# A change to a kernel

A Trainium2 kernel in raw Bass. Each change is traced through the code before it is run; then its result is given, and at the end why.

## The inputs

From the reference program:

~~~python
kernel_name = 'mk_recurrent_d1_jaxref_r2_ae2d22'
~~~

The reference program's inputs, by name, type and shape:

~~~text
L0_attn_x: float32 [4, 1024, 1024]
L0_attn_wq: float32 [1024, 1024]
L0_attn_wk: float32 [256, 1024]
L0_attn_wv: float32 [256, 1024]
L0_attn_wo: float32 [1024, 1024]
L0_ffn_in_gamma: float32 [1024]
L0_ffn_in_beta: float32 [1024]
L0_ffn_agg_w: float32 [1024, 1024]
L0_ffn_agg_b: float32 [1024]
L0_ffn_pn_gamma: float32 [1024]
L0_ffn_pn_beta: float32 [1024]
L0_ffn_d1_w: float32 [1024, 4096]
L0_ffn_d1_b: float32 [4096]
L0_ffn_d2_w: float32 [4096, 1024]
L0_ffn_d2_b: float32 [1024]
L0_ffn_bc_w: float32 [1024, 1024]
L0_ffn_bc_b: float32 [1024]
L0_ffn_gate_w: float32 [1024, 1024]
L0_ffn_gate_b: float32 [1024]
L0_ffn_out_gamma: float32 [1024]
L0_ffn_out_beta: float32 [1024]
~~~

## The kernel

This version passes the check below. Parts that the changes do not touch are left out, as marked.

~~~python
from contextlib import ExitStack
import numpy as np
import concourse.bass as bass
from concourse import mybir
F32 = mybir.dt.float32
F32R = mybir.dt.float32r
BF16 = mybir.dt.bfloat16
ALU = mybir.AluOpType
ACT = mybir.ActivationFunctionType
AX = mybir.AxisListType
P = 128
B, T, D = 4, 1024, 1024
H, KV, HD = 32, 8, 32
# ... lines 14 to 18 left out
HALF = T // 2
EO = HD // 2
PAIRS = H // 8
GROUPS = B * KV
# ... lines 23 to 97 left out
SQUARE = 32
SPREAD = HALF // SQUARE
A0 = 6
def build_kernel(nc, x, wqT, wkT, wvT, woT, in_g, in_b, agg_w, agg_b, pn_g, pn_b, d1_w, d1_b, d2_w, d2_b,
# ... lines 102 to 107 left out
    v_d = dram("v_scratch", (GROUPS, P, NT, HD), F32)
    y_d = dram("y_scratch", (1 + GROUPS, P, T), F32)
# ... lines 110 to 133 left out
def project_phase(nc, x, wqT, wkT, wvT, in_g, in_b, rope_c, rope_s, xt_d, q_d, k_d, v_d,
# ... lines 135 to 139 left out
    with ExitStack() as ctx:
        def sb(name, shape, dt):
            return ctx.enter_context(nc.sbuf_tensor(name, shape, dt))
        def ps(name, shape, dt):
            return ctx.enter_context(nc.psum_tensor(name, shape, dt))
        def sem(name):
            return ctx.enter_context(nc.semaphore(name))
# ... lines 147 to 316 left out
        def _(dve):
            for w, v in ((r_out, 1), (xt_out[0], 1), (xt_out[1], 1), (v_out, 1), (r2_done, 1),
                         (mul_done, 2), (vo_done, 2)):
                dve.sem_inc(w, v)
            def statistics(m):
# ... lines 322 to 327 left out
                dve.sem_inc(issue, 1)
# ... lines 329 to 333 left out
            def normalise(m):
                dve.wait_ge(rstd_done, m + 1)
                for t in range(4):
                    nc.vector.tensor_scalar(xin[:, t, :], xin[:, t, :], mv[:, t, 0:1], rstd[:, t:t + 1],
                                            ALU.subtract, ALU.mult).then_inc(xn_done, 1)
# ... lines 339 to 342 left out
            def last_tokens():
# ... lines 344 to 349 left out
                for k, eps in enumerate((EPS_X, EPS_F)):
# ... lines 351 to 356 left out
                    link(nc.vector.tensor_scalar(xl, xl, lmv[:, 0:1], lrs, ALU.subtract, ALU.mult))
                dve.wait_ge(gb_in, 32)
                link(nc.vector.tensor_tensor(xl, xl, gl, ALU.mult))
                nc.vector.tensor_tensor(xl, xl, bl, ALU.add).then_inc(xl_done, 1)
            statistics(0)
            normalise(0)
# ... lines 363 to 369 left out
            def turn(b, final):
                for half in range(2):
                    n = 2 * b + half
                    tok = slice(half * HALF, (half + 1) * HALF)
                    for q in range(NP):
                        if q == 1 and not (final and half):
                            normalise(n + 1)
# ... lines 377 to 381 left out
                        for o, e, s in ((0, 0, 0), (1, 0, 1), (2, 1, 1), (3, 1, 0)):
                            last = nc.vector.tensor_tensor(rt[:, o, :], bank[:, e, :], cs[:, s, tok], ALU.mult)
# ... lines 384 to 394 left out
                    for t in range(4):
                        for k in x_tiles(NP + t, final and half):
                            rest_x(n + 1, 1 - half, k)
            with dve.Fori(0, B - 1) as b:
                turn(b, False)
            turn(B - 1, True)
        @block.tensor
        def _(pe):
            def transpose_x(m, k, first=False):
                if k == 0:
                    pe.wait_ge(xn_done, 4 * m + 4)
                if not (first and k < 2):
                    pe.wait_ge(x2_done, KT * m + k - 1)
                for t in range(4):
                    last = nc.tensor.transpose(tr[k % 2][:, t * P:(t + 1) * P], xin[:, t, k * P:(k + 1) * P], ident[:])
                last.then_inc(tr_done, 1)
            def product(out, lhs, rhs):
                parts = [(0, 0), (0, 1), (1, 0)]
                for k in range(KT):
                    for a, c in parts:
                        last = nc.tensor.matmul(out, lhs[a](k), rhs[c](k), start=(k == 0 and (a, c) == (0, 0)),
                                                stop=(k == KT - 1 and (a, c) == (1, 0)))
                return last
            ws = (w1, w2)
            pe.wait_ge(const_ready, 8)
            for k in range(KT):
                transpose_x(0, k, first=True)
            pe.wait_ge(w2_done, KT)
            def turn(b, final):
                for half in range(2):
                    n = 2 * b + half
                    xs = [lambda k, p=p: xt[p][half][:, k, :] for p in range(2)]
                    pe.wait_ge(x2_done, KT * n + KT)
                    for q in range(NP):
                        bank = eo[(half + q) % 2]
                        pe.wait_ge(mul_done, NP * n + q + 1)
                        for e in range(2):
                            c0 = q * 256 + e * P
                            last = product(bank[:, e, :], [lambda k, w=w: w[:, k, c0:c0 + P] for w in ws], xs)
                            if e == 1:
                                last.then_inc(pair_done, 1)
                            for k in x_tiles(q, final and half)[e:e + 1]:
                                transpose_x(n + 1, k)
                        if q == 3 and final and half:
                            pe.wait_ge(xl_done, 1)
                            for k in range(KT):
                                last = nc.tensor.transpose(tr[0][:, k * B:(k + 1) * B], xl[:, k * P:(k + 1) * P], ident[0:B, 0:B])
                            last.then_inc(xlt_full, 1)
                    for t in range(4):
                        pe.wait_ge(vo_done, 4 * n + t + 1)
                        last = product(pv[t % 2][:, 0:KV * HD],
                                       [lambda k, p=p: xt[p][half][:, k, t * P:(t + 1) * P] for p in range(2)],
                                       [lambda k, w=w: w[:, k, QK + 256:WN] for w in ws])
                        last.then_inc(v_done, 1)
                        for k in x_tiles(NP + t, final and half):
                            transpose_x(n + 1, k)
            with pe.Fori(0, B - 1) as b:
                turn(b, False)
            turn(B - 1, True)
X_TR = [[], [], [0, 1], [2, 3], [4, 5], [6], [7], [], []]
def x_tiles(step, last_block):
    return [] if last_block else X_TR[step]
def attention_phase(nc, agg_w, agg_b, pn_g, pn_b, d1_w, d1_b, d2_w, d2_b, bc_b, pick,
                    q_d, k_d, v_d, y_d, ident, ident16, mask_q, mask_k, mhalf, bcast, xlt,
                    gate_w, xt_d, wch, xa, qs0, ks):
    QR = 3 * HD
    with ExitStack() as ctx:
        def sb(name, shape, dt):
            return ctx.enter_context(nc.sbuf_tensor(name, shape, dt))
        def ps(name, shape, dt):
            return ctx.enter_context(nc.psum_tensor(name, shape, dt))
        def sem(name):
            return ctx.enter_context(nc.semaphore(name))
        qs = [qs0, sb("qs1", [QR + 1, 2, REP, HALF], F32R)]
        vs = [sb(f"vs{i}", [P, NT, HD], F32) for i in range(2)]
        pr = [sb(f"pr{i}", [P, REP, PROB_W[i]], F32) for i in range(2)]
        acc = sb("acc", [P, REP, HALF], F32)
        acc0 = sb("acc0", [P, REP, HALF - P], F32)
        ones = sb("ones", [P, HD], F32)
        mx = [sb(f"mx{i}", [P, 2, REP, 4], F32) for i in range(2)]
# ... lines 475 to 481 stand in the diff
        hpre = sb("hpre", [P, KT, B], F32)
        b1c = sb("b1c", [P, KT], F32)
        t_in = sb("t_in", [P, KT, 32], F32)
        h_in = sb("h_in", [P, KT, 32], F32)
        th32 = sb("th", [P, KT, 32], F32)
        th = th32[:, :, 0:B]
        cen = sb("cen", [P, KT, B], F32)
        sq = sb("sq", [P, KT, B], F32)
        s1 = sb("s1", [P, B], F32)
        s2 = sb("s2", [P, B], F32)
        ve = sb("f_ve", [P, B], F32)
        rs = sb("f_rs", [P, B], F32)
        onesd = sb("onesd", [P, P], F32)
        fvec = sb("fvec", [P, 4, KT], F32)
        fbias = sb("fbias", [P, HALF], F32)
        picks = pr[0][:, 0, 0:2 * B * P]
        mxp = [ps(f"mxp{i}", [P, 2 * HALF], F32) for i in range(2)]
        stp = [ps(f"stp{i}", [P, HALF], F32) for i in range(2)]
        yp = ps("yp", [P, HALF], F32)
        trp = ps("trp", [P, 512], F32)
        k_in = [sem(f"a_k_in{i}") for i in range(2)]
        q0_in = [sem(f"a_q0_in{i}") for i in range(2)]
        q1_in = [sem(f"a_q1_in{i}") for i in range(2)]
        v_in = [sem(f"a_v_in{i}") for i in range(2)]
# ... lines 506 to 512 stand in the diff
        pick_done, bcast_done = sem("a_pick"), sem("a_bcast")
        st_done, act_done, add_done, add0_done = sem("a_st"), sem("a_act"), sem("a_add"), sem("a_add0")
        mx_done, mx_free = sem("a_mx"), sem("a_mx_free")
        pv_done, ys_done = sem("a_pv"), sem("a_ys")
        tr_full, tr_free = sem("a_tr_full"), sem("a_tr_free")
        hp_done, h_done, t_done = sem("a_hp"), sem("a_h"), sem("a_t")
        ln_sum, ln_rs = sem("a_ln_sum"), sem("a_ln_rs")
        sq_done = sem("a_sq")
        x0_in = sem("a_x0_in")
        link_s = sem("a_link")
        block = ctx.enter_context(nc.Block())
        TR0 = 7
        TR_STEP = NT * TRN + 2
        def trb(s, c, par):
            return TR0 + s * TR_STEP + (2 * c + par) * TRN
        uses = [{"fa": 0, ("mt", 1): 1, "fb": 2, "ft": 3, ("ss", 1): 4, ("ss", 0): 5, ("mt", 0): 6},
                {"fa": 0, ("mt", 1): 1, "fb": 2, "ft": 3, ("ss", 1): 4, "l0": 5, ("ss", 0): 6, "l1": 7, ("mt", 0): 8},
                {"fa": 0, ("mt", 1): 1, "fb": 2, "ft": 3, ("ss", 1): 4, ("ss", 0): 5, "ga": 6, "gb": 7}]
        def turns(engine, turn):
            for s in range(STEPS):
                with engine.Fori(0, CH - 1) as c:
                    for par in range(2):
                        turn(s, c, par, uses[0])
                for par in range(2):
                    if s < STEPS - 1:
                        turn(s, CH - 1, par, uses[par])
                    else:
                        turn(s, CH - 1, par, uses[2 * par], 2 - par)
        def products(e, n):
            return NPV * n + PV_ORDER.index(e) + 2
        LAST = trb(STEPS - 1, CH - 1, 1) + len(uses[2])
        @block.sync
        def _(sp):
            def load_v(par, m):
                sp.dma_start(vs[par][:], v_d[bass.ds(m, 1)].rearrange("a p t d -> (a p) t d")).then_inc(v_in[par], 16)
            def load_w(burst, src):
                for kh in range(2):
                    sp.dma_start(wch[burst][:, 2 * kh:2 * kh + 2, :], src(kh * 512 + burst * 256)
                                 .rearrange("(k p) n -> p k n", p=P)).then_inc(w_in[burst], 16)
            def whole(w):
                return lambda r: w[r:r + 256, :]
            def d1_chunk(c):
                return lambda r: d1_w[r:r + 256, bass.ds(c * D, D)]
            def d2_chunk(c):
                return lambda r: d2_w[bass.ds(c * D + r, 256), :]
            def load_q(half, par, blk):
                done = (q0_in, q1_in)[half][par]
                for p0, part in ((0, 0), (HD, 0), (2 * HD, 1)):
                    sp.dma_start(f32(qs[par][p0:p0 + HD, half, :, :]),
                                 q_d[bass.ds(blk, 1), part].rearrange("a e (f g) t -> (a e f) g t", g=2 * REP)
                                 [:, par * REP:(par + 1) * REP, half * HALF:(half + 1) * HALF]).then_inc(done, 16)
            def load_k(par, m):
                for p0, np_, part in ((0, 2 * HD, slice(0, 2)), (2 * HD, HD, slice(0, 1))):
                    sp.dma_start(f32(ks[par][p0:p0 + np_]), k_d[bass.ds(m // KV, 1), part]
                                 .rearrange("a r e (f g) t -> (a r e f) g t", g=KV)[:, bass.ds(m % KV, 1), :]
                                 .rearrange("p g t -> p (g t)")).then_inc(k_in[par], 16)
            def move_mt(half, par):
                sp.dma_start(f32(qs[par][QR:QR + 1, half, :, :]).rearrange("a h t -> a (h t)"),
                             f32(mt[half][:])).then_inc(m_in[2 * half + par], 16)
            def store_y(half, slot):
                sp.dma_start(y_d[bass.ds(slot, 1), :, half * HALF:(half + 1) * HALF]
                             .rearrange("a p t -> (a p) t"), ys[half][:]).then_inc(y_out[half], 16)
            load_w(0, whole(agg_w))
            load_w(1, whole(agg_w))
            for r, v in enumerate((agg_b, pn_g, pn_b, d2_b)):
                sp.dma_start(fvec[:, r, :], v).then_inc(c_in, 16)
            sp.dma_start(b1c[:], d1_b[0]).then_inc(b1_in, 16)
            load_v(0, 0)
            sp.wait_ge(init, 1)
            for nb in range(2):
                for r in range(B):
                    sp.dma_start(fbias[64 * nb + r:64 * nb + r + 1, :], bc_b[:, nb * HALF:(nb + 1) * HALF]).then_inc(c_in, 16)
            sp.wait_ge(tr_full, 3)
            load_w(0, whole(d1_w[:, 0:D]))
            sp.wait_ge(tr_full, 4)
            load_w(1, whole(d1_w[:, 0:D]))
            sp.wait_ge(tr_free, 3)
            move_mt(0, 0)
            load_q(0, 1, 0)
            def turn(s, c, par, use, left=3):
                it = s * CH + c
                n = it * 2 + par
                nxt = 1 - par
                tb = trb(s, c, par)
                if left > 1:
                    sp.wait_ge(st_done, NST * n + 1)
                    load_k(nxt, n + 1)
                    load_q(1, nxt, it + par)
                    sp.wait_ge(pv_done, products((1, 7), n))
                    load_v(nxt, n + 1)
                sp.wait_ge(tr_free, tb + use[("mt", 1)] + 2)
                move_mt(1, par)
                cn = (c + par) % CH
                cw = (cn + CH * ((it + 1) // (STEPS * CH))) % (CH + 1)
                sp.wait_ge(tr_full, tb + use["fa"] + 1)
                load_w(0, d2_chunk(c) if par == 0 else d1_chunk(cw))
                if left > 2:
                    sp.wait_ge(st_done, NST * n + HALF_ST + 1)
                    load_q(0, par, it + 1)
                sp.wait_ge(tr_full, tb + use["fb"] + 1)
                load_w(1, d2_chunk(c) if par == 0 else d1_chunk(cw))
                if par == 1 and left > 1:
                    sp.wait_ge(hp_done, it + 1)
                    sp.dma_start(b1c[:], d1_b[bass.ds(cn, 1)].rearrange("a p k -> (a p) k")).then_inc(b1_in, 16)
                if left == 1:
                    sp.wait_ge(tr_full, tb + use[("ss", 0)] + 1)
                    sp.dma_start(picks, pick).then_inc(c_in, 16)
                    sp.wait_ge(tr_full, tb + use["ga"] + 1)
                    load_w(0, whole(gate_w))
                sp.wait_ge(yn_done, 2 * n + 3)
                store_y(1, n)
                if left == 1:
                    sp.wait_ge(tr_full, tb + use["gb"] + 1)
                    load_w(1, whole(gate_w))
                if left > 1:
                    sp.wait_ge(tr_free, tb + use[("mt", 0)] + 2)
                    move_mt(0, nxt)
                sp.wait_ge(yn_done, 2 * n + 4)
                store_y(0, n + 1)
            turns(sp, turn)
            sp.wait_ge(yn_done, 2 * GROUPS + 3)
            store_y(1, GROUPS)
            for half in range(2):
                sp.wait_ge(y_out[half], 16 * (GROUPS + half) + 1)
            for par in range(2):
                sp.wait_ge(v_in[par], 16 * (GROUPS // 2))
                sp.wait_ge(w_in[par], 32 * (GROUPS + 3))
                sp.wait_ge(k_in[par], 32 * (GROUPS // 2))
                sp.wait_ge(q0_in[par], 48 * (GROUPS // 2))
                sp.wait_ge(q1_in[par], 48 * (GROUPS // 2))
            sp.wait_ge(b1_in, 16 * (GROUPS // 2))
        @block.gpsimd
        def _(pool):
            nc.gpsimd.memset(fbias[:], 0.0).then_inc(init, 1)
            for t in (t_in, h_in, th32):
                nc.gpsimd.memset(t[:], 0.0).then_inc(init, 1)
            nc.gpsimd.memset(onesd[:], 1.0 / D).then_inc(init, 1)
            for i in range(2):
                pool.wait_ge(init, 5 + i)
                nc.gpsimd.memset(f32(ks[i][QR:QR + 1, :]), -1.0).then_inc(init, 1)
            pool.wait_ge(init, 7)
            nc.gpsimd.memset(vs[1][:], 1.0).then_inc(init, 1)
            nc.gpsimd.memset(ones[:], 1.0).then_inc(init, 1)
            nc.gpsimd.memset(acc[:], 1.0).then_inc(init_p, 1)
            nc.gpsimd.memset(pr[1][:, :, PROB_W[1] - 768:], 1.0).then_inc(init_p, 1)
            def ln_pool(k, tu):
                pool.wait_ge(tr_free, tu + 2)
                nc.gpsimd.tensor_tensor(rs[:], ve[:], mhalf[:], ALU.pow).then_inc(ln_rs, 1)
                nc.gpsimd.tensor_tensor(th, th, fvec[:, 3, :].unsqueeze(2).to_broadcast([P, KT, B]), ALU.add)
                pool.wait_ge(ln_rs, 3 * k + 1)
                nc.gpsimd.tensor_tensor(cen[:], cen[:], rs[:].unsqueeze(1).to_broadcast([P, KT, B]),
                                        ALU.mult).then_inc(ln_rs, 1)
                pool.wait_ge(ln_rs, 3 * k + 2)
                nc.gpsimd.tensor_tensor(cen[:], cen[:], fvec[:, 1, :].unsqueeze(2).to_broadcast([P, KT, B]),
                                        ALU.mult).then_inc(ln_rs, 1)
# ... lines 668 to 677 stand in the diff
                    pool.wait_ge(act_done, NST * n + LAST_UNIT[(1, j)] + 1 - NST + A0)
                    pool.wait_ge(add_done, NADD * n + k + 1)
                    nc.gpsimd.tensor_tensor(acc[:, :, c0:HALF], acc[:, :, c0:HALF], pr[1][:, :, at:at + HALF - c0],
                                            ALU.add).then_inc(add_done, 1)
            def turn(s, c, par, use, left=3):
                n = (s * CH + c) * 2 + par
                tb = trb(s, c, par)
                late_additions(n)
                pool.wait_ge(tr_full, tb)
                for j in (1, 2, 3):
                    at, c0 = prob_piece(0, j)
                    if j > 1:
                        pool.wait_ge(add0_done, 3 * n + j - 1)
                    pool.wait_ge(act_done, NST * n + LAST_UNIT[(0, j)] + 1 + A0)
                    other = pr[0][:, :, P:HALF] if j == 1 else acc0[:, :, c0 - P:HALF - P]
                    nc.gpsimd.tensor_tensor(acc0[:, :, c0 - P:HALF - P], other, pr[0][:, :, at:at + HALF - c0],
                                            ALU.add).then_inc(add0_done, 1)
                for j in (1, 2, 3, 4):
                    at = prob_piece(1, j)[0]
                    if j == 1:
                        pool.wait_ge(tr_full, tb + use[("ss", 1)] + 1)
                    else:
                        pool.wait_ge(add_done, NADD * n + 3 + j)
# ... lines 701 to 710 stand in the diff
            pool.wait_ge(init_p, 3)
# ... lines 712 to 718 stand in the diff
            def copy_burst(tu):
                act.wait_ge(tr_full, tu + 1)
                nc.scalar.activation(fsb[:], trp[:], ACT.Copy).then_inc(tr_free, 1)
            def max_rows(half, tu):
                act.wait_ge(tr_full, tu + 1)
                nc.scalar.activation(mt[half][:], trp[0:REP * 4, 0:P], ACT.Copy).then_inc(tr_free, 1)
            def copy_y(half, k, pieces):
                act.wait_ge(pv_done, pieces)
                act.wait_ge(y_out[half], 16 * k + 1)
                nc.scalar.activation(ys[half][:], yp[:], ACT.Copy).then_inc(ys_done, 1)
            def squares(tu):
                act.wait_ge(tr_free, tu + 2)
                nc.scalar.activation(sq[:], cen[:], ACT.Square).then_inc(sq_done, 1)
            max_rows(0, 1)
            copy_burst(2)
            squares(5)
            def turn(s, c, par, use, left=3):
                it = s * CH + c
                n = it * 2 + par
                tb = trb(s, c, par)
                for u, (half, j, i) in enumerate(ST):
                    act.wait_ge(st_done, NST * n + u + 2)
                    if u == 0:
                        act.wait_ge(tr_full, tb)
                    if u == HALF_ST:
                        act.wait_ge(pv_done, NPV * n + 1)
                        act.wait_ge(add_done, NADD * n + 1)
                    if u == LAST_UNIT[(1, 4)] + 1:
                        act.wait_ge(tr_full, tb + use[("ss", 1)] + 1)
                    at, c0 = prob_piece(half, j)
                    at += i * P - half * HALF - c0
                    nc.scalar.activation(pr[half][:, :, at:at + P], stp[u % 2][:].rearrange("p (h t) -> p h t", h=REP),
                                         ACT.Exp, scale=SCALE).then_inc(act_done, 1)
                    for e in ACT_PLAN[u]:
                        if e[0] == "fc":
                            copy_burst(tb + use["fa"])
                        elif e[0] == "cy":
                            copy_y(e[1], n, products((1, 7) if e[1] else (0, 3), n))
                        elif e[0] == "gc":
                            if "ga" in use:
                                copy_burst(tb + use["ga"])
                        elif e[0] == "mt":
                            if e not in use:
                                continue
                            if e[1] == 0:
                                act.wait_ge(m_in[par], (it + 1) * 16)
                            elif par == 1:
                                act.wait_ge(m_in[2], (it + 1) * 16)
                            else:
                                act.wait_ge(st_done, n * NST + 1)
                            max_rows(e[1], tb + use[e])
                        elif e[0] == "lc" and "l0" in use:
                            squares(tb + use["l0"])
                        elif e[0] == "ge" and par == 0:
                            act.wait_ge(hp_done, it + 1)
                            nc.scalar.activation(h_in[:, :, 0:B], hpre[:], ACT.Gelu).then_inc(h_done, 1)
            turns(act, turn)
            copy_y(1, GROUPS, products((1, 7), GROUPS))
        @block.vector
        def _(dve):
            links = {"n": 0}
            def link(ins, base):
                links["n"] += 1
                ins.then_inc(link_s, 1)
                dve.wait_ge(link_s, base + links["n"])
            def bc(ap, n):
                return ap.unsqueeze(2).to_broadcast([ap.shape[0], ap.shape[1], n])
            def rows(ap):
                return ap.unsqueeze(1).to_broadcast([P, KT, B])
            def layernorm_sum():
                nc.vector.tensor_reduce(s1[:], th.rearrange("p k r -> p r k"), AX.X, ALU.add).then_inc(ln_sum, 1)
            def layernorm_centre(tu):
                dve.wait_ge(tr_full, tu + 1)
                nc.vector.tensor_tensor(cen[:], th, rows(trp[:, 0:B]), ALU.subtract).then_inc(tr_free, 1)
            def layernorm_squares(k):
                dve.wait_ge(sq_done, k + 1)
                nc.vector.tensor_reduce(s2[:], sq[:].rearrange("p k r -> p r k"), AX.X, ALU.add).then_inc(ln_sum, 1)
            def layernorm_var(tu):
                dve.wait_ge(tr_full, tu + 1)
# ... lines 798 to 810 stand in the diff
                dve.sem_inc(issue_v, 1)
                w, step = (i + 1) * P, 2 * HALF // per
                c0 = P if i == 4 else 0
                for hh in range(per):
                    last = nc.vector.tensor_tensor_reduce(
                        out=bcast[:, k % 2, hh * step:hh * step + w], in0=mxp[k % 2][:, hh * step + c0:hh * step + c0 + w], in1=mask_q[:, T - w:T],
                        scale=1.0, scalar=3 * NEG, op0=ALU.add, op1=ALU.max, accum_out=mx[par][:, i // 4, h + hh, i % 4:i % 4 + 1])
                last.then_inc(mx_free, 1)
            def add_burst(tu):
                dve.wait_ge(tr_full, tu + 1)
                nc.vector.tensor_tensor(fsb[:], trp[:], fsb[:], ALU.add).then_inc(tr_free, 1)
            def four(ap):
                return ap.rearrange("p (n c) r -> p n c r", n=2)
            def chunk_out(tu, into, base, addend):
                dve.wait_ge(tr_full, tu + 1)
                v = trp[:].rearrange("p (c n k r) -> p n c r k", c=4, n=2, k=2)
                link(nc.vector.tensor_tensor(four(fr[:]), v[:, :, :, 0:B, 0], four(addend), ALU.add), base)
                return nc.vector.tensor_tensor(four(into), v[:, :, :, 0:B, 1], four(fr[:]), ALU.add)
            for w, v in ((st_done, 1), (pv_done, 1), (add_done, 1), (ys_done, 1), (k_in[0], 32), (q0_in[0], 48), (q1_in[0], 48), (tr_free, 2), (tr_full, 1), (act_done, A0),
                         (y_out[0], 1), (y_out[1], 1), (yn_done, 2)):
                dve.sem_inc(w, v)
            dve.wait_ge(init, 5)
            nc.vector.tensor_copy(t_in[:, :, 0:B], xlt[:]).then_inc(t_done, 1)
            steps = {8: 1, 10: 2, 12: 3, 14: 4}
            for k in range(MX_LATE + 1):
                step = steps.get(k)
                if step == 1:
                    add_burst(3)
                elif step == 2:
                    dve.wait_ge(c_in, 16 * 12)
                    chunk_out(4, th, 0, bc(fvec[:, 0, :], B)).then_inc(tr_free, 1)
                    dve.wait_ge(tr_free, 6)
                    layernorm_sum()
                elif step == 3:
                    layernorm_centre(5)
                    layernorm_squares(0)
                elif step == 4:
                    layernorm_var(6)
                if k < MX_LATE:
                    row_max(k, k, 0)
            BASE = links["n"]
            def turn(s, c, par, use, left=3):
                it = s * CH + c
                base = it * LINKS_TURN + s * LINKS_STEP + BASE
                if par == 0:
                    links["n"] = 0
                n = it * 2 + par
                tb = trb(s, c, par)
                for slot in PLAN:
                    for e in slot:
                        if e[0] == "mx":
                            ahead = e[1] < MX_LATE
                            if ahead and left == 1:
                                continue
                            row_max(e[1], (n + ahead) * NMX + e[1], 1 - par if ahead else par)
                        elif e[0] == "rc":
                            reciprocals(e[1], n, tb + use[("ss", e[1])])
                        elif e[0] == "fs":
                            add_burst(tb + use["fb"])
                        elif e[0] == "ft":
                            tu = tb + use["ft"]
                            if par == 0:
                                dve.wait_ge(b1_in, (it + 1) * 16)
                                chunk_out(tu, hpre[:], base, bc(b1c[:], B)).then_inc(tr_free, 1)
                                dve.wait_ge(tr_free, tu + 2)
                                dve.sem_inc(hp_done, 1)
                            else:
                                chunk_out(tu, th, base, th).then_inc(tr_free, 1)
                                dve.wait_ge(tr_free, tu + 2)
                                if left == 1:
                                    dve.sem_inc(t_done, 1)
                        elif e[0] == "pk" and left == 1:
                            dve.wait_ge(pick_done, e[1] + 1)
                            nc.vector.tensor_copy(bcast[:, e[1], :], mxp[e[1] % 2][:]).then_inc(bcast_done, 1)
                        elif e[0] == "gs" and "gb" in use:
                            add_burst(tb + use["gb"])
                            dve.wait_ge(tr_free, tb + use["gb"] + 2)
                            nc.vector.tensor_tensor(fsb[:], fsb[:], fbias[:], ALU.add).then_inc(t_done, 1)
                        elif e[0] == "ls" and "l0" in use:
                            layernorm_sum()
# ... lines 891 to 899 left out
            reciprocals(1, GROUPS, LAST)
        @block.tensor
        def _(pe):
# ... lines 903 to 919 left out
            def scores(u, count, par):
# ... lines 921 to 925 left out
                if i == j:
                    last = nc.tensor.matmul(bank, ident16[:], mask_k[:].unsqueeze(1).to_broadcast([P, REP, P]),
# ... lines 928 to 935 left out
            def prob_sums(half, tu):
                fill(tu)
                pieces = [(acc, 0, HALF)] if half == 1 else [(pr[0], 0, P), (acc0, P, HALF)]
                for src, c0, c1 in pieces:
                    for h in range(REP):
                        last = nc.tensor.matmul(trp[h * HD:(h + 1) * HD, c0:c1], ones[:], src[:, h, 0:c1 - c0],
                                                start=True, stop=True)
                last.then_inc(tr_full, 1)
            def last_sums(tu):
                fill(tu)
                for j in (4, 5, 6, 7):
                    at, c0 = prob_piece(1, j)
                    for h in range(REP):
                        src = acc[:, h, :] if j == 4 else pr[1][:, h, at:at + HALF - c0]
                        last = nc.tensor.matmul(trp[h * HD:(h + 1) * HD, c0:HALF], ones[:], src,
                                                start=(j == 4), stop=(j == 7))
                last.then_inc(tr_full, 1)
            def fill(tu):
                pe.wait_ge(tr_free, tu + 1)
            def max_transpose(half, tu, par):
                fill(tu)
                nc.tensor.transpose(trp[0:REP * 4, 0:P], mx[par][:, half, :, :].rearrange("p h i -> p (h i)"),
                                    ident[:]).then_inc(tr_full, 1)
            def burst(which, tu, src, calls, parts=(0, 1)):
                if parts[0] == 0:
                    fill(tu)
                    pe.wait_ge(w_in[which], calls)
                for kk in parts:
                    for nb in range(2):
                        for kh in range(2):
                            r = 32 * (2 * nb + kh)
                            last = nc.tensor.matmul(trp[r:r + 32, :], src[:, kh * 4 + which * 2 + kk, :],
# ... lines 968 to 971 left out
            def burst_transpose(tu):
                fill(tu)
                for cc in range(4):
                    last = nc.tensor.transpose(trp[:, cc * P:(cc + 1) * P], fsb[:, cc * P:(cc + 1) * P], ident[:])
                last.then_inc(tr_full, 1)
            def mean(tu, v, count):
                fill(tu)
                pe.wait_ge(ln_sum, count)
                nc.tensor.matmul(trp[:, 0:B], onesd[:], v[:], start=True, stop=True).then_inc(tr_full, 1)
# ... lines 981 to 1004 left out
            def turn(s, c, par, use, left=3):
# ... lines 1006 to 1008 left out
                for u in range(NST):
# ... lines 1010 to 1014 left out
                    for e in PLAN[u]:
                        if e[0] == "pv":
# ... lines 1017 to 1022 left out
                            if j == 0:
                                pe.wait_ge(ys_done, 2 * n + half + 2)
# ... lines 1025 to 1043 left out
                        elif e[0] == "ga" and "ga" in use:
                            pe.wait_ge(t_done, STEPS + 2)
                            burst(0, tb + use["ga"], th32, (GROUPS + 2) * 32)
                        elif e[0] == "gb" and "gb" in use:
                            burst(1, tb + use["gb"], th32, (GROUPS + 2) * 32)
                        elif e[0] == "pk" and left == 1:
                            b = e[1]
                            if b == 0:
                                pe.wait_ge(mx_free, GROUPS * NMX)
# ... lines 1053 to 1081 left out
            pe.wait_ge(act_done, GROUPS * NST + A0)
            values(1, 6, 1)
            values(1, 7, 1)
            pe.wait_ge(add_done, NADD * GROUPS + 1)
# ... lines 1086 to 1088 left out
def output_phase(nc, x, woT, gate_b, out_g, out_b, xt_d, y_d, mhalf, bcast, wch, xa, ya, o2_last, out):
    TILES = B * NT
    with ExitStack() as ctx:
        def sb(name, shape, dt):
            return ctx.enter_context(nc.sbuf_tensor(name, shape, dt))
        def ps(name, shape, dt):
            return ctx.enter_context(nc.psum_tensor(name, shape, dt))
        def sem(name):
            return ctx.enter_context(nc.semaphore(name))
# ... lines 1098 to 1147 left out
        def _(pool):
            def load_xa(nn):
                pool.sem_inc(issue, 1)
# ... lines 1151 to 1153 left out
            def load_ya(nn):
                pool.sem_inc(issue, 1)
# ... lines 1156 to 1190 left out
        def _(dve):
            for w, v in ((out_done[0], 1), (out_done[1], 1), (o_free, 2)):
                dve.sem_inc(w, v)
# ... lines 1194 to 1202 left out
            with dve.Fori(0, TILES // 2) as m:
                for par in range(2):
# ... lines 1205 to 1211 left out
                    def stats(src, eps, which):
# ... lines 1213 to 1215 left out
                        dve.sem_inc(issue_v, 1)
# ... lines 1217 to 1225 left out
                    link(nc.vector.tensor_scalar(A, X, mv[:, 0:1], rstd[:, 0:1], ALU.subtract, ALU.mult))
                    link(nc.vector.tensor_tensor(C, C, bcast[:, bass.ds(n // NT, 1), :]
                                                 .rearrange("p a d -> p (a d)"), ALU.mult))
                    link(nc.vector.tensor_tensor(A, A, C, ALU.add))
                    stats(A, EPS_F, 1)
                    link(nc.vector.tensor_scalar(A, A, mv[:, 0:1], rstd[:, 1:2], ALU.subtract, ALU.mult))
                    link(nc.vector.tensor_tensor(A, A, vecs[1], ALU.mult))
# ... lines 1233 to 1236 left out
                    link(nc.vector.tensor_tensor(A, A, C, ALU.mult))
                    nc.vector.tensor_tensor(A, op[par][:], A, ALU.mult).then_inc(o_free, 1)
# ... lines 1239 to 1315 left out
~~~

## The check

Each version is built for the chip and then run in the instruction-level simulator with its race detector on. The run must end, and the outputs must be finite and agree with the reference within bounds. A version can fail by a data race, a semaphore race, a deadlock, NaN or inf, wrong values, a read of memory that it has not written, or a refusal by the build. The simulator fills memory that was never written with NaN and refuses most reads of bytes that still belong to an earlier tile. The race detector takes semaphore waits and drains, with what follows from them, as order. Queue order serves between TensorE's matmuls and transposes, except in the row-tile case below; on another engine it does not order a compute instruction's write after an earlier compute instruction's read, whatever the distance. It also counts as data races, when nothing orders them, two engines on one PSUM bank and 32-partition quadrant, reads included; two matmuls from different row tiles of one tiling mode into one bank and quadrant; and two Pool instructions in which different Q7 cores both read or both write the same 16 partitions, the cores being counted from each operand's start partition. A wait on an engine's compute instruction covers its earlier compute instructions. Most reads of SBUF or PSUM bytes last written under another tensor's name are refused, padding included.

## Change 1, to the kernel above

~~~diff
--- before.py
+++ after.py
@@ -475,7 +475,6 @@
         mt = [sb(f"mt{i}", [REP * 4, P], F32R) for i in range(2)]
         sq_t = sb("sq_t", [P, SPREAD, SQUARE], F32)
         rr = [sb(f"rr{i}", [P, SPREAD], F32) for i in range(2)]
-        rinv = [sb(f"rinv{i}", [P, HALF], F32) for i in range(2)]
         ys = [sb(f"ys{i}", [P, HALF], F32) for i in range(2)]
         fsb = sb("fsb", [P, HALF], F32)
         fr = sb("fr", [P, KT, B], F32)
@@ -506,7 +505,7 @@
         m_in = [sem(f"a_m_in{i}") for i in range(4)]
         w_in = [sem(f"a_w_in{i}") for i in range(2)]
         y_out = [sem(f"a_y_out{i}") for i in range(2)]
-        rr_done, rc_done, yn_done = sem("a_rr"), sem("a_rc"), sem("a_yn")
+        sq_done, rr_done, rc_done, yn_done = sem("a_sq_done"), sem("a_rr"), sem("a_rc"), sem("a_yn")
         b1_in, c_in = sem("a_b1_in"), sem("a_c_in")
         issue_v = sem("a_issue_v")
         init, init_p = sem("a_init"), sem("a_init_p")
@@ -668,10 +667,6 @@
                 pool.wait_ge(ln_rs, 3 * k + 3)
                 nc.gpsimd.tensor_tensor(t_in[:, :, 0:B], cen[:], fvec[:, 2, :].unsqueeze(2).to_broadcast([P, KT, B]),
                                         ALU.add).then_inc(t_done, 1)
-            def normalise(half, n):
-                pool.wait_ge(ys_done, 2 * n + 3 - half)
-                pool.wait_ge(rc_done, 2 * n + 2 - half)
-                nc.gpsimd.tensor_tensor(ys[half][:], ys[half][:], rinv[half][:], ALU.mult).then_inc(yn_done, 1)
             def late_additions(n):
                 for k, j in enumerate((5, 6, 7)):
                     at, c0 = prob_piece(1, j)
@@ -701,10 +696,7 @@
                     pool.wait_ge(act_done, NST * n + LAST_UNIT[(1, j)] + 1 + A0)
                     other = pr[1][:, :, 0:HALF] if j == 1 else acc[:]
                     nc.gpsimd.tensor_tensor(acc[:], other, pr[1][:, :, at:at + HALF], ALU.add).then_inc(add_done, 1)
-                    if j == 1:
-                        normalise(1, n)
                     if j == 2:
-                        normalise(0, n)
                         if "l1" in use:
                             ln_pool(s + 1, tb + use["l1"])
             ln_pool(0, 6)
@@ -712,7 +704,6 @@
             for part in range(2):
                 nc.gpsimd.dma_start(xa[part], xt_d[0, part, :, :, 0:P]).then_inc(x0_in, 16)
             turns(pool, turn)
-            normalise(1, GROUPS)
             pool.wait_ge(x0_in, 32)
         @block.scalar
         def _(act):
@@ -798,13 +789,17 @@
                 nc.vector.tensor_scalar(ve[:], trp[:, 0:B], EPS_F, None, ALU.add).then_inc(tr_free, 1)
             def reciprocals(half, k, tu):
                 dve.wait_ge(tr_full, tu + 1)
-                nc.vector.transpose(sq_t[:].rearrange("p a u -> p (a u)"), trp[:]).then_inc(tr_free, 1)
-                dve.wait_ge(tr_free, tu + 2)
+                nc.vector.transpose(sq_t[:].rearrange("p a u -> p (a u)"), trp[:]).then_inc(sq_done, 1)
+                dve.wait_ge(sq_done, 2 * k + 2 - half)
                 nc.vector.reciprocal(rr[half][:], sq_t[:, :, 0]).then_inc(rr_done, 1)
-                dve.wait_ge(yn_done, 2 * k + 2 - half)
                 dve.wait_ge(rr_done, 2 * k + 2 - half)
-                nc.vector.transpose(rinv[half][:], rr[half][:].unsqueeze(2).to_broadcast([P, SPREAD, SQUARE])
+                nc.vector.transpose(trp[:], rr[half][:].unsqueeze(2).to_broadcast([P, SPREAD, SQUARE])
                                     ).then_inc(rc_done, 1)
+                dve.wait_ge(ys_done, 2 * k + 3 - half)
+                dve.wait_ge(rc_done, 2 * k + 2 - half)
+                nc.vector.tensor_tensor(ys[half][:], ys[half][:], trp[:], ALU.mult).then_inc(yn_done, 1)
+                dve.wait_ge(yn_done, 2 * k + 4 - half)
+                dve.sem_inc(tr_free, 1)
             def row_max(k, count, par):
                 i, h, per = MX[k]
                 dve.wait_ge(mx_done, count + 1)
~~~

### Trace

1. Hunks in order.
- Hunk 1 removes the SBUF tensors `rinv[0..1]`.
- Hunk 2 allocates a semaphore "a_sq_done" under the Python name `sq_done`.
- Hunk 3 removes Pool `normalise`, with its waits on `ys_done` and `rc_done` and its `yn_done` increment.
- Hunks 4 and 5 remove the calls `normalise(1, n)`, `normalise(0, n)` and `normalise(1, GROUPS)`.
- Hunk 6 rewrites DVE `reciprocals`. The first transpose now increments `sq_done`. The second transpose writes PSUM `trp`. The multiply of `ys[half]` moves to DVE. `tr_free` is raised at the end by `dve.sem_inc`.

2. Which semaphore is `sq_done`? Hunk 2 binds it near line 508. The later, unchanged line `sq_done = sem("a_sq")` binds it again. All closures are defined after that, so `reciprocals` uses "a_sq". That is the semaphore `squares` increments with `ACT.Square).then_inc(sq_done, 1)` and `layernorm_squares` waits on with `dve.wait_ge(sq_done, k + 1)`. "a_sq_done" stays unused. One counter now has two producers.

3. Running `sq_done` by hand.
- Prologue: ACT runs `squares(5)`, and DVE `layernorm_squares(0)` waits for 1. The value is 1 before the first turn.
- In `uses[0]`, ("ss", 1) is 4 and ("ss", 0) is 5, so half 1 comes first in each turn.
- Turn n=0, half 1: the transpose will raise the value to 2, but the wait is `2*0 + 2 - 1 = 1`. It is already met.
- Turn 0, half 0: the transpose will raise it to 3. The wait is 2, which the Square and the half-1 transpose together supply.
- If there is a middle turn n=8 in the first step, half 1: the earlier increments total 1 + 16 = 17, and the wait is 17. Later steps add one Square each, so the lead grows.
- Last call `reciprocals(1, GROUPS, LAST)`: the wait is 33, and the earlier increments total at least 33.

Every such wait is met before its own transpose completes.

4. What does that leave unordered? `nc.vector.transpose(sq_t...)` writes `sq_t`, and the next DVE instruction `nc.vector.reciprocal(rr[half][:], sq_t[:, :, 0])` reads it. The old code ordered them with `dve.wait_ge(tr_free, tu + 2)`, which the diff removes. The Trainium skill, "VectorE: DVE Perf Modes", states that the drain after each DVE op does not make a read-after-write on the same engine safe, and that a semaphore is one thing that does. The wait for 1 orders the reciprocal after ACT's `squares(5)` only. The write and read of `sq_t` have no order on turn 0, half 1.

5. Is the wait itself reported as a semaphore race? At turn 0 the wait for 1 has one earlier increment, the Square. That increment is already ordered before the wait by the prologue's `dve.wait_ge(sq_done, 1)`. The transpose's increment from 1 to 2 is in flight as the wait passes and is not ordered with it. It does not take the counter to the waited value, since the value was reached earlier in every schedule. The wait is stale, not ambiguous, though a detector could still name the unordered increment. How it labels this is not printed, so this stays the second candidate.

6. The reverse effect. With `"l0" in use`, the layernorm wait is for `k + 1`, a small number, while the counter has already gained two per turn. The DVE `tensor_reduce` of `sq` then does not wait for ACT's Square that writes `sq`. This is a cross-engine race on `sq`, first met at the end of step s=0, far later than step 4. The call site is in the lines left out.

7. Is the new operand legal? `nc.vector.transpose(trp[:], ...)` writes fp32 [128, 512] into PSUM, exactly one 2 KiB bank. The Trainium skill, "PSUM — Partial Sum Buffer", allows VectorE writes of 4-byte dtypes and at most one tensor input from PSUM. The multiply has `ys` in SBUF and `trp` as its one PSUM input, so it is legal. The old first transpose already read PSUM. Whether the builder accepts a PSUM destination for a DVE transpose is not printed; no printed rule refuses it.

8. Ordering on `trp`.
- The second transpose overwrites what the first read. It follows `dve.wait_ge(rr_done, 2k+2-half)`, which is 1 at turn 0, half 1, and 2 at half 0. That is the reciprocal's own increment, and a wait on it covers the earlier DVE instructions. The write after the read is ordered.
- The multiply waits on `rc_done` for 1, then 2, which is its own transpose.
- PE's next `fill(tu+1)` waits for `tr_free` at tu+2. That value now comes after `dve.wait_ge(yn_done, 2k+4-half)`. With `yn_done` preset to 2, the wait is 3 for half 1 and 4 for half 0 at k=0, the multiply's own increment. The last call waits for 35 = 2 + 33, matching `sp.wait_ge(yn_done, 2 * GROUPS + 3)`.
- Accumulation: `prob_sums` and `mean` use `start=True`. `last_sums` starts all four quadrants at j=4. The flags of `burst` are left out; the DVE write does not alter the bits.

The bank is held until DVE finishes with it.

9. Ordering on `ys`. The waits `ys_done >= 2k+3-half` are 2 and 3 at k=0, the same numbers Pool used. ACT's `copy_y` still waits on `y_out`, and `store_y` waits on `yn_done` at 2n+3 and 2n+4. The removed `dve.wait_ge(yn_done, 2k+2-half)` guarded `rinv`, which is gone. The rewrite of `rr[half]` follows the previous call's `yn_done` wait, which covers the transpose that read it.

10. Removed Pool waits. `normalise` gave Pool waits on `ys_done` and `rc_done`. The `acc` additions keep their own waits on `tr_full`, `add_done` and `act_done`. `ln_pool` keeps `tr_free` at tu+2. No printed Pool access depended on the removed waits.

11. Can it deadlock? `tr_free` at tu+2 now needs `ys_done`, which needs ACT `copy_y`, which needs `pv_done` at `products(...)`. If PE's plan places the next `fill` before those products, or ACT's plan places a `tr_full` wait for that next use before the "cy" entry, a cycle forms. `PLAN`, `ACT_PLAN` and `PV_ORDER` are left out. In program order the reciprocal of step 4 executes before `dve.wait_ge(ys_done, ...)` in the first call, so the race is met before any such stall.

12. Ranking. The unordered write and read of `sq_t` arises on every schedule at turn 0, half 1, because the shared `sq_done` already holds 1. A semaphore-race label for the same wait is possible but less well supported. The race on `sq` comes later. A deadlock or a build refusal rests on unseen lines. The forecast is a data race between the first transpose and `nc.vector.reciprocal`.

Verdict before the run: it fails with a data race (chance of passing: 3 in 100).

### Result

The version failed with a data race.

~~~text
RaceCondition: Single-core race (core 0)
READ(sq_t) without proper synchronization with prior op WRITE(sq_t) which is DVE instruction #581, but this READ is only synchronized with DVE instructions through #576.
Prior Instruction I-7728 : DVE StreamTranspose wait:S[a_tr_full]>=R[DVE_tmp_7713] out=[dt.float32@sq_t_set:[[512, 128], [1, 512]]] in=[dt.float32@trp_set:[[512, 128], [1, 512]]]  update:S[a_sq]++1
Current Instruction I-7734 : DVE Reciprocal wait:S[a_sq]>=R[DVE_tmp_7731] out=[dt.float32@rr1_set:[[16, 128], [1, 16]]] in=[dt.float32@sq_t_set:[[512, 128], [32, 16]]]  update:S[a_rr]++1
~~~

## Trying a fix

Steps 2 to 4 found this. The message's I-7728 raises S[a_sq], and I-7734 also waits on S[a_sq]: the rebound `sq_done`. Its count of 1 came from the Square, so the read of sq_t is ordered through #576 only, short of WRITE #581.

~~~diff
--- before.py
+++ after.py
@@ -506,5 +506,5 @@
         w_in = [sem(f"a_w_in{i}") for i in range(2)]
         y_out = [sem(f"a_y_out{i}") for i in range(2)]
-        sq_done, rr_done, rc_done, yn_done = sem("a_sq_done"), sem("a_rr"), sem("a_rc"), sem("a_yn")
+        sqt_done, rr_done, rc_done, yn_done = sem("a_sqt_done"), sem("a_rr"), sem("a_rc"), sem("a_yn")
         b1_in, c_in = sem("a_b1_in"), sem("a_c_in")
         issue_v = sem("a_issue_v")
@@ -790,6 +790,6 @@
             def reciprocals(half, k, tu):
                 dve.wait_ge(tr_full, tu + 1)
-                nc.vector.transpose(sq_t[:].rearrange("p a u -> p (a u)"), trp[:]).then_inc(sq_done, 1)
-                dve.wait_ge(sq_done, 2 * k + 2 - half)
+                nc.vector.transpose(sq_t[:].rearrange("p a u -> p (a u)"), trp[:]).then_inc(sqt_done, 1)
+                dve.wait_ge(sqt_done, 2 * k + 2 - half)
                 nc.vector.reciprocal(rr[half][:], sq_t[:, :, 0]).then_inc(rr_done, 1)
                 dve.wait_ge(rr_done, 2 * k + 2 - half)
~~~

The transpose alone now raises `sqt_done`: 1 and 2 in the first group, 65 in the last call, exactly the waited values. `squares` and `layernorm_squares` again have `sq_done` to themselves, so the later race on `sq` goes too. The semaphore total is unchanged. What remains is the risk that holding `trp` until `ys_done` closes a waiting cycle in the left-out plans; the printed counts otherwise fit, so a pass is somewhat likelier than a deadlock. Chance of passing: 64 in 100.

The patched version passed the check.

The run confirms that a separate semaphore ends the reported race and that no deadlock or other fault follows in the simulator; the patched version was not run on a chip. The patch cures the fault, adds no order beyond what each pair needs, and gives up no part of the change. The forecast's "the later race on `sq` goes too" leans on step 6's left-out call site, and no run showed that race.

## Why change 1 failed

The deciding rule: a read after a write on VectorE needs ordering that queue order does not give. The check enforces it. The Trainium skill, "VectorE: DVE Perf Modes", reports stale reads on trn2 where no semaphore stands between. A chip can therefore be exposed too; this transpose and reciprocal pair was not run on one. Before the change, `dve.wait_ge(tr_free, tu + 2)` protected the read.

The trace in hindsight. The forecast of the trace was right. Steps 2 to 4 decided it.

Two counts are false, since `GROUPS = B * KV` is 32. Step 3: "the wait is 33"; it is 65, against at least 65 earlier increments. Step 8: "35 = 2 + 33"; it is 67 = 2 + 65.

Step 3's "n=8 in the first step" rested on `CH`, and steps 6 and 11 on left-out lines. The message settles step 5 as a data race. The transpose's increment is ordered after the Square's, which the wait for 1 counted, through the prologue's `dve.wait_ge(sq_done, k + 1)`, so it does not race with that wait. The patched version clears the doubts of steps 7 and 11 for the build and simulator only. Its separate semaphore also takes away the shared count behind step 6's race on `sq`, which no run shows.

To carry over. When a change adds a semaphore, search the whole function for another binding of the same Python name. Then list every increment of the semaphore actually bound, and check that each wait value cannot be reached before the instruction it is meant to cover has completed.
